# A change to a kernel

A Trainium2 kernel in Tile for eight cores. Each change is traced through the code before it is run; then its result is given, and at the end why.

## The inputs

From the reference program:

~~~python
kernel_name = 'mk_hybrid_d1_jaxref_r8_e5d653'
~~~

The reference program's inputs, by name, type and shape, before any split over the cores:

~~~text
L0_attn_a_x: bfloat16 [4, 1024, 128]
L0_attn_a_qkv_w: bfloat16 [384, 128]
L0_attn_a_qkv_b: bfloat16 [384]
L0_attn_a_out_w: bfloat16 [128, 128]
L0_attn_a_out_b: bfloat16 [128]
L0_attn_b_Wq_down: bfloat16 [128, 1024]
L0_attn_b_Wk_down: bfloat16 [128, 1024]
L0_attn_b_Wv_down: bfloat16 [128, 1024]
L0_attn_b_Wq_up_c: bfloat16 [64, 4]
L0_attn_b_Wq_up_e: bfloat16 [64, 4]
L0_attn_b_Wk_up_c: bfloat16 [64, 4]
L0_attn_b_Wk_up_e: bfloat16 [64, 4]
L0_attn_b_Wv_up: bfloat16 [64, 8]
L0_attn_b_Wc: bfloat16 [128, 128]
L0_ffn_W_exp: bfloat16 [128, 512]
L0_ffn_b_exp: bfloat16 [512]
L0_ffn_up_weights: bfloat16 [9, 256, 2, 2]
L0_ffn_up_bias: bfloat16 [512]
L0_ffn_down_weights: bfloat16 [9, 256, 2, 2]
L0_ffn_W_con: bfloat16 [512, 128]
L0_ffn_b_con: bfloat16 [128]
L0_ffn_down_bias: bfloat16 [128]
~~~

## The kernel

This version passes the check below. Parts that the changes do not touch are left out, as marked.

~~~python
import math
import ml_dtypes
import numpy as np
from concourse import bass, mybir
from concourse.libnrt import (
    TRN2_NUM_CORES_PER_NODE,
    PhysicalAddress,
    get_dma_mask_from_physical,
    logical_to_physical_core_id,
)
from concourse.kernels.custom_comms.operand import DstId, remote_transfer
F32 = mybir.dt.float32
BF = mybir.dt.bfloat16
ALU = mybir.AluOpType
ACTF = mybir.ActivationFunctionType
NODE = TRN2_NUM_CORES_PER_NODE
BF_NP = ml_dtypes.bfloat16
NBS = (3, 2)
CHUNKS = [[0, 1], [2], [3]]
OFFSET = 60.0
ALL8 = ("core_a", "core_b", "hbm")
def input_shard_spec():
    return {
        "L0_attn_b_Wq_down": (None, ALL8),
        "L0_attn_b_Wk_down": (None, ALL8),
        "L0_attn_b_Wv_down": (None, ALL8),
        "L0_ffn_W_exp": (ALL8, None),
        "L0_ffn_W_con": (None, ALL8),
    }
def _bf(a):
    return np.ascontiguousarray(np.asarray(a, dtype=np.float32).astype(BF_NP))
def _consts():
    c = {}
    ident = np.eye(128)
    sel = np.zeros((128, 4, 4, 32))
    sels = np.zeros((128, 4, 4, 32))
    for h in range(16):
        for d in range(8):
            sel[h * 8 + d, h // 4, h % 4, d] = 1
            sels[h * 8 + d, h // 4, h % 4, 8] = 1
    c["sel"] = _bf(np.concatenate([ident, sels.reshape(128, 512), sel.reshape(128, 512)], 1))
    tab = np.zeros((2, 128, 1536))
    dtab = np.zeros((2, 128, 17, 64))
    trig = np.zeros((2, 8, 2, 1024), dtype=np.float32)
    inv = (1.0 / np.float32(10000.0) ** (np.arange(0, 4, 2, dtype=np.float32) / np.float32(4))).astype(np.float32)
    fr = (np.arange(1024, dtype=np.float32)[:, None] * inv[None, :]).astype(np.float32)
    emb = np.concatenate([fr, fr], -1)
    cos, sin = np.cos(emb), np.sin(emb)
    for cc in range(2):
# ... lines 50 to 54 left out
        for j in range(4):
# ... lines 56 to 63 left out
            tab[cc, b + 20, 512:] = -OFFSET
        trig[cc, :4, 0, :] = 1
        trig[cc, 4:, 0, :] = cos[allt].T
        trig[cc, 4:, 1, :] = sin[allt].T
        kj = np.concatenate([64 * cc + np.arange(64), 64 * (1 - cc) + np.arange(64)])
        qi = 64 * cc + np.arange(64)
# ... lines 70 to 73 left out
    c["tab"] = _bf(tab.reshape(256, 1536))
    c["trig"] = np.ascontiguousarray(trig.reshape(16, 2048))
    c["dtab"] = _bf(dtab.reshape(256, 17 * 64))
    cols = np.zeros((128, 8), dtype=np.float32)
# ... lines 78 to 101 left out
def _phys(logical, node):
    return logical_to_physical_core_id(logical, node, trn_type="TRN2")
# ... lines 104 to 121 left out
def kernel(tc, ins, outs):
    nc = tc.nc
    C = _consts()
    dram = {k: nc.inline_tensor(v, name="c_" + k) for k, v in C.items()}
    G8 = [list(range(8))]
    v, sc, pe, gp = nc.vector, nc.scalar, nc.tensor, nc.gpsimd
    from collections import deque
    from contextlib import ExitStack
    es = ExitStack()
    with es:
        cp = es.enter_context(tc.sbuf_pool(name="const", bufs=1))
        wk = es.enter_context(tc.sbuf_pool(name="work", bufs=2))
# ... lines 134 to 137 left out
        def ct(name, shape, dt=BF):
            return cp.tile(shape, dt, name=name)
        def misc(dt=F32):
            return psM.tile([128, 512 if dt == F32 else 1024], dt, name="misc", tag="misc")
        def big(i):
            return psS[i].tile([128, NBS[i], 512], F32, name="S%d" % i, tag="S")
# ... lines 144 to 146 left out
        X = ct("X", [128, 2, 4, 128])
# ... lines 148 to 151 left out
        sc.dma_start(out=sel[:, 0:640], in_=dram["sel"][:, 0:640])
        for s_, eng, pid in ((0, nc.sync, pid_s), (1, sc, pid_a)):
# ... lines 154 to 162 left out
        sc.dma_start(out=brow[:], in_=ins["L0_attn_a_qkv_b"][:].unsqueeze(0))
        cols = ct("cols", [128, 8], F32)
        sc.dma_start(out=cols[:], in_=dram["cols"][:, :])
# ... lines 166 to 202 left out
        trig = ct("trig", [128, 2, 1024], F32)
# ... lines 204 to 213 left out
        WE = ct("WE", [128, 2, 16, 32])
# ... lines 215 to 227 left out
        def ln_stats(src, n, tag):
            st = wk.tile([128, n, 6], F32, name="st" + tag)
            mv = wk.tile([128, n, 2], F32, name="mv" + tag)
            ve = wk.tile([128, n], F32, name="ve" + tag)
            rs = wk.tile([128, n], F32, name="rs" + tag)
            for i in range(n):
                v.bn_stats(st[:, i, :], src[i])
            for i in range(n):
                v.bn_aggr(mv[:, i, :], st[:, i, :])
            v.tensor_scalar(ve[:], mv[:, :, 1], 1e-5, None, ALU.add)
            gp.tensor_tensor(rs[:], ve[:], nhalf[:, 0:n], op=ALU.pow)
            return mv, rs
        def gen_layernorm(src, n, dst, tag):
            mv, rs = ln_stats([src[:, i, :] for i in range(n)], n, tag)
            yield
            for i in range(n):
                v.tensor_scalar(dst[:, i, :], src[:, i, :], mv[:, i, 0:1], rs[:, i : i + 1], ALU.subtract, ALU.mult)
        def to_feature_major(src, n, dst):
            ps = misc(BF)
            for i in range(n):
                pe.transpose(ps[:, i * 128 : (i + 1) * 128], src[:, i, :], ident)
            v.tensor_copy(dst, ps[:, 0 : n * 128])
# ... lines 250 to 260 left out
        ps = misc(BF)
# ... lines 262 to 269 left out
        Z = ct("Z", [128, 2, 4, 2, 64])
        qc = ct("qc", [128, 512])
        prod = ct("prod", [128, 512])
        def norm_half(hf, mv, rs):
            norm_half_b(hf, norm_half_a(hf, mv, rs))
        def norm_half_a(hf, mv, rs):
            xn = wk.tile([128, 2, 2, 128], BF, name="xn")
            nm = wk.tile([128, 2], F32, name="nm")
            v.scalar_tensor_tensor(nm[:], mv[:, 2:4, 0], -1.0, rs[:, 2:4], op0=ALU.mult, op1=ALU.mult)
            for i in range(2):
                v.tensor_scalar(xn[:, 0, i], X[:, 0, 2 * hf + i], mv[:, i, 0:1], rs[:, i : i + 1], ALU.subtract, ALU.mult)
                sc.activation(xn[:, 1, i], X[:, 1, 2 * hf + i], ACTF.Identity, bias=nm[:, i : i + 1], scale=rs[:, 2 + i : 3 + i])
            return xn
        def norm_half_b(hf, xn):
            ps = misc(BF)
            for i in range(4):
                pe.transpose(ps[:, i * 128 : (i + 1) * 128], xn[:, i // 2, i % 2], ident)
            v.tensor_copy(Z[:, hf].rearrange("p k s r -> p s k r"), ps[:, 0:512].rearrange("p (s k r) -> p s k r", s=2, r=64))
        def stats_half(hf):
            return ln_stats([X[:, s_, 2 * hf + i] for s_ in range(2) for i in range(2)], 4, "x")
        def products(hf):
            c0 = 256 * hf
            ps, ps2 = misc(), misc()
            pe.matmul(ps[:, 0:256], wT[:, 0, :], Z[:, hf, :, 0], start=True, stop=True)
            pe.matmul(ps2[:, 0:256], wT[:, 1, :], Z[:, hf, :, 0], start=True, stop=True)
            v.tensor_scalar(qc[:, c0 : c0 + 256], ps[:, 0:256], bcol[:, 4:5], None, ALU.add)
            v.tensor_tensor(prod[:, c0 : c0 + 256], ps2[:, 0:256], qc[:, c0 : c0 + 256], op=ALU.mult)
        def prep_q(g, hf):
            ps = misc()[:, 0:256]
            c0, c1 = 256 * hf, 256 * hf + 256
            pe.matmul(ps, WE[:, 0, 4 * g : 4 * g + 4, :].rearrange("p h e -> p (h e)"), Z[:, hf, :, 0], start=True, stop=False)
            pe.matmul(ps, selsg(g), prod[:, c0:c1], start=False, stop=True)
            v.scalar_tensor_tensor(qlo[g][:, c0:c1], ps, bcol[:, g : g + 1], tab[:, c0:c1], op0=ALU.add, op1=ALU.add)
            v.tensor_scalar(qno[g][:, c0:c1], qlo[g][:, c0:c1], cols[:, 1:2], None, ALU.mult)
            v.tensor_scalar(qup[g][:, c0:c1], qlo[g][:, c0:c1], cols[:, 0:1], None, ALU.mult)
        def prep_k(g, half, h0, h1):
# ... lines 306 to 313 left out
            v.scalar_tensor_tensor(
# ... lines 315 to 318 left out
                op0=ALU.mult,
                op1=ALU.add,
            )
        def value_mm(ps, o, wv, z):
            pe.matmul(ps[:, o : o + 128], z.rearrange("p s r -> p (s r)"), wv, start=True, stop=True, skip_group_check=True)
        def prep_v(hf):
            ps = misc()
            for kb in range(4):
                value_mm(ps, kb * 128, wT[:, 2, :], Z[:, hf, kb])
            v.tensor_copy(vA[:, 4 * hf : 4 * hf + 4, :, 0:8], ps[:].rearrange("p (k h d) -> p k h d", h=16, d=8))
        def gen_prep(g):
            for half in range(2):
                prep_k(g, half, 0, 2)
                yield
            prep_q(g, 0)
            yield
        def gen_prep2():
            products(1)
            yield
            for g in range(4):
                prep_q(g, 1)
                yield
# ... lines 341 to 343 left out
        bvr = ct("bvr", [1, 128])
        gp.tensor_copy(brc[:, 0:512].rearrange("o (h e) -> o h e", h=16)[:, :, 0:8], bsrc[:, 0])
        gp.tensor_copy(brc[:, 512:640].rearrange("o (h d) -> o h d", h=16), bsrc[:, 0])
        gp.tensor_copy(bvr[:].rearrange("o (h d) -> o h d", h=16), bsrc[:, 2])
        for fin in fins:
            gp.memset(fin[:], 1.0)
        gp.memset(vB[:, :, :, 8:9], 1.0)
        bcol = ct("bcol", [128, 6], F32)
        norm_half(0, *mv0)
        xn1 = norm_half_a(1, *mv1)
        ps = misc()
        for t in range(6):
            lt = brc[:, 128 * t : 128 * t + 128] if t < 5 else bvr[:]
            pe.matmul(ps[:, t : t + 1], lt, ones[:, 0:1], start=True, stop=True, skip_group_check=True)
        v.tensor_copy(bcol[:], ps[:, 0:6])
        products(0)
# ... lines 360 to 363 left out
        def gen_start():
            prep_v(0)
            yield
            prep_k(0, 0, 1, 2)
            prep_k(0, 1, 1, 2)
            yield
            prep_v(1)
            yield
        class Part:
            pass
        seq = []
        def make_parts(ci, causal):
            qts = CHUNKS[ci]
            total = sum(min(128, 128 * qt + 128 - 64 * kb) for qt in qts for kb in range(2 * qt + 2)) if causal else 4096
            limit = min(512, -(-total // (-(-total // 512)) // 64) * 64)
# ... lines 379 to 381 left out
            if causal:
                halves = [t for t in todo if t[2] - t[1] == 64]
                todo = [t for t in todo if t not in halves]
                todo.insert(0, halves[0])
                if len(halves) > 1:
                    todo.insert(1 + (limit - 64) // 128, halves[1])
            for kb, lo, hi in todo:
                if True:
                    if used + hi - lo > limit:
                        banks.append((cur, used))
                        cur, used = [], 0
                    assert hi - lo == 128 or not used
                    cur.append((kb, lo, hi, used))
                    used += hi - lo
            banks.append((cur, used))
            info = []
            for slots, w in banks:
                runs, diags = [], []
                for kb, lo, hi, o in slots:
                    for t in range(lo // 64, hi // 64):
                        src = 3 if causal else (1 if t < kb else 2 if t == kb else 0)
                        oo = o + 64 * t - lo
                        r = runs[-1] if runs else None
                        if r and r[0] == kb and r[1] == src and r[3] == 64 * t and r[4] + r[3] - r[2] == oo:
                            r[3] = 64 * t + 64
                        else:
                            runs.append([kb, src, 64 * t, 64 * t + 64, oo])
                        if t == kb:
                            diags.append(oo)
                info.append((slots, w, runs, diags))
            if causal:
                order = [(h, b) for b in range(len(banks)) for h in range(16)]
            else:
                order = [(4 * g + j, b) for g in range(4) for b in range(len(banks)) for j in range(4)]
            parts = []
            while order:
                n = 1
                nb = NBS[len(seq) % 2]
                n = min(nb, len(order))
                p = Part()
                p.ent = [(h, b, info[b]) for h, b in order[:n]]
                order = order[n:]
                p.ci, p.causal, p.q0 = ci, causal, qts[0]
                p.first = p.last = False
                p.need = []
                p.si = len(seq) % 2
                p.pi = len(seq) % 4
                seq.append(p)
                parts.append(p)
            parts[0].first = parts[-1].last = True
            return parts
        def emit_qk(p):
            p.S = big(p.si)
            nr = max(len(e[2][2]) for e in p.ent)
            for ri in range(nr):
                for bi, (h, b, (slots, w, runs, diags)) in enumerate(p.ent):
                    if ri >= len(runs):
                        continue
                    kb, src, lo, hi, o = runs[ri]
                    g, r0 = h // 4, 32 * (h % 4)
                    qop = (qlo, qup, qno, qB)[src][g]
                    kop = (kB if p.causal else kA)[g]
                    pe.matmul(
                        p.S[:, bi, o : o + hi - lo],
                        kop[r0 : r0 + 32, kb].rearrange("p a r -> p (a r)"),
                        qop[r0 : r0 + 32, lo:hi],
                        start=(ri == 0),
                        stop=(ri == len(runs) - 1),
                        skip_group_check=True,
                    )
        def emit_exp(p):
            n = len(p.ent)
            p.P = Ps[p.pi][:, :, 64:576]
            p.P0 = Ps[p.pi]
            i = 0
            while i < n:
                j = i + 1
                w = p.ent[i][2][1]
                while j < n and p.ent[j][2][1] == w:
                    j += 1
                sc.activation(p.P[:, i:j, 0:w], p.S[:, i:j, 0:w], ACTF.Exp)
                i = j
            i = 0
            while i < n:
                j = i + 1
                while j < n and p.ent[j][1] == p.ent[i][1] and p.ent[j][0] == p.ent[j - 1][0] + 1:
                    j += 1
                h0 = p.ent[i][0]
                for o in p.ent[i][2][3]:
                    pd = p.P[:, i:j, o : o + 64]
                    if p.causal:
                        v.tensor_tensor(pd, pd, dtab[:, 16:17, :].to_broadcast([128, j - i, 64]), op=ALU.min)
                    else:
                        v.tensor_tensor(pd, pd, dtab[:, h0 : h0 + j - i, :], op=ALU.mult)
                i = j
        def emit_pv(p, acc):
            vt = vB if p.causal else vA
            jobs = []
            for bi, (h, b, (slots, w, runs, diags)) in enumerate(p.ent):
                for kb, lo, hi, o in slots:
                    jobs.append((any(o <= d < o + hi - lo for d in diags), bi, h, kb, lo, hi, o))
            jobs.sort(key=lambda t: t[0])
            for ji, (_, bi, h, kb, lo, hi, o) in enumerate(jobs):
                qt = lo // 128
                base = ((qt - p.q0) * 16 + h) * 9
                pe.matmul(
                    acc[:, base : base + 9],
                    p.P0[:, bi, o + hi - lo - 64 : o + hi - lo + 64],
                    vt[:, kb, h, :],
                    start=(p.first and ji == 0),
                    stop=False,
                    skip_group_check=True,
                )
        def new_acc():
            acc = psA.tile([128, 512], F32, name="acc", tag="acc")
            return acc
        def normalise(n, acc):
            av = acc[:, 0 : n * 144].rearrange("p (t h e) -> p t h e", t=n, h=16)
            rec = wk.tile([128, n, 16], F32, name="rec")
            v.reciprocal(rec[:], av[:, :, :, 8])
            ao = wk.tile([128, n, 16, 8], BF, name="ao")
            for i in range(n):
                v.tensor_tensor(ao[:, i], av[:, i, :, 0:8], rec[:, i, :].unsqueeze(2).to_broadcast([128, 16, 8]), op=ALU.mult)
            for lim, op in ((1e30, ALU.is_le), (1e-30, ALU.is_ge)):
                v.scalar_tensor_tensor(good[:, 0:n], av[:, :, :, 8], lim, good[:, 0:n], op0=op, op1=ALU.mult)
            return ao
        def gen_project(n, ao, wo, base_x, out_x):
            aT = wk.tile([128, n * 128], BF, name="aT")
            to_feature_major(ao[:].rearrange("p t h d -> p t (h d)"), n, aT[:])
            yield
            ps = misc()
            for i in range(n):
                pe.matmul(ps[:, i * 128 : (i + 1) * 128], aT[:, i * 128 : (i + 1) * 128], wo, start=True, stop=True, skip_group_check=True)
            v.tensor_tensor(out_x, ps[:, 0 : n * 128].rearrange("p (t d) -> p t d", t=n), base_x, op=ALU.add)
        woT = ct("woT", [128, 128])
        xb = ct("xb", [128, 4, 128], F32)
        fb = ct("fb", [128, 128], F32)
        ab = ct("ab", [128, 128], F32)
        def gen_bias():
            ps = misc(BF)
            pe.transpose(ps[:, 0:128], outw[:], ident)
            v.tensor_copy(woT[:], ps[:, 0:128])
            bvb = ct("bvb", [128, 128])
            v.tensor_copy(bvb[:], bcol[:, 5:6].to_broadcast([128, 128]))
            yield
            ps = misc()
            pe.matmul(ps[:, 0:128], ones[:], rows[:, 1, :], start=True, stop=False, skip_group_check=True)
            pe.matmul(ps[:, 0:128], ones[:], rows[:, 2, :], start=False, stop=True, skip_group_check=True)
            v.tensor_copy(fb[:], ps[:, 0:128])
            yield
            ps = misc()
            pe.matmul(ps[:, 0:128], bvb[:], woT[:], start=True, stop=False, skip_group_check=True)
            pe.matmul(ps[:, 0:128], ones[:], rows[:, 0, :], start=False, stop=True, skip_group_check=True)
            v.tensor_copy(ab[:], ps[:, 0:128])
            gp.tensor_tensor(xb[:], X[:, 0], ab[:].unsqueeze(1).to_broadcast([128, 4, 128]), op=ALU.add)
            yield
        F = {}
        def gen_fold():
# ... lines 540 to 561 left out
            yu = wk.tile([128, 4, 17], F32, name="yu")
            v.tensor_copy(yu[:], ps[:, 0:128].rearrange("p (c f) -> p c f", c=4)[:, :, 0:17])
            yd = wk.tile([128, 4, 16], F32, name="yd")
            gp.tensor_copy(yd[:], wcon[:])
            yield
            dco = ct("dco", [128, 2, 9, 4, 2], F32)
            for u in range(2):
                for s in (7, 8):
                    pat = "p (a b) k -> p a b k" if s == 7 else "p (b a) k -> p a b k"
                    d = dco[:, u, s].rearrange(pat, a=2)
                    w = bw2[:, u, s - 7]
                    gp.tensor_copy(d[:, :, :, 0], w[:, :, 0:4:3])
                    for bit in range(2):
                        off = (1 + bit) if u == 0 else (2 - bit)
                        gp.tensor_copy(d[:, :, bit, 1], w[:, :, off])
            for u in range(2):
                ps = misc()
                for s in range(7):
# ... lines 580 to 583 left out
                    for k in range(2):
                        pe.matmul(out[:, :, k], bsel[:, s, 0, :], w0[k], start=True, stop=False, skip_group_check=True)
                        pe.matmul(out[:, :, k], bsel[:, s, 1, :], w1[k], start=False, stop=True, skip_group_check=True)
                v.tensor_copy(dco[:, u, 0:7].rearrange("p s c k -> p (s c k)"), ps[:, 0:56])
                yield
# ... lines 589 to 592 left out
            v.tensor_copy(mine[:, 0:80], ps[:, 0:80])
            v.tensor_scalar(mine[:, 32:64], ps[:, 32:64], 1.0 / math.sqrt(8.0), None, ALU.mult)
            yield
            ys, ws = [yu, yd], (17, 16)
            for step in range(9):
                t1s = []
                for u in range(2):
                    s = step if u == 0 else 8 - step
                    t1 = wk.tile([128, 4, ws[u]], F32, name="t1%d" % u)
                    gp.tensor_tensor(t1[:], ys[u][:], dco[:, u, s, :, 0].unsqueeze(2).to_broadcast([128, 4, ws[u]]), op=ALU.mult)
                    t1s.append(t1)
                yps = []
                for u in range(2):
                    s = step if u == 0 else 8 - step
                    if s < 7:
                        st = 2**s
                        yp = wk.tile([128, 4, ws[u]], F32, name="yp%d" % u)
                        f = lambda t, a, b: t[a:b].rearrange("p c f -> p (c f)")
                        if st < 32:
                            v.stream_shuffle(f(yp, 0, 128), f(ys[u], 0, 128), [i ^ st for i in range(32)])
                        else:
                            for a in range(0, 128, st):
                                b = a ^ st
                                v.tensor_copy(f(yp, a, a + st), f(ys[u], b, b + st))
                        yps.append([(yp[:], slice(0, 4))])
                    elif s == 7:
                        yps.append([(ys[u][:, 1 - c :: 2, :], slice(c, 4, 2)) for c in range(2)])
                    else:
                        yps.append([(ys[u][:, 2 - 2 * c : 4 - 2 * c, :], slice(2 * c, 2 * c + 2)) for c in range(2)])
                yield
                t2s = []
                for u in range(2):
                    s = step if u == 0 else 8 - step
                    t2 = wk.tile([128, 4, ws[u]], F32, name="t2%d" % u)
                    for src, cs in yps[u]:
                        b_ = dco[:, u, s, cs, 1].unsqueeze(2).to_broadcast([128, src.shape[1], ws[u]])
                        v.tensor_tensor(t2[:, cs, :], src, b_, op=ALU.mult)
                    t2s.append(t2)
                for u in range(2):
                    yn = wk.tile([128, 4, ws[u]], F32, name="yn%d" % u)
                    gp.tensor_tensor(yn[:], t1s[u][:], t2s[u][:], op=ALU.add)
                    ys[u] = yn
                yield
# ... lines 636 to 638 left out
            beff = ct("beff", [128, 4], F32)
            ps = misc(BF)
            pe.transpose(ps[:, 0:4], upr[:], ident[0:4, 0:4])
            v.tensor_tensor(beff[:], yu[:, :, 16], ps[:, 0:4], op=ALU.add)
            allw = ct("allw", [128, 8, 208])
            with tc.collective(replica_groups=G8, shared_outs=[allw[:]], sems=1, stream="w") as cc:
                inc = cc.remote_dma_broadcast_einops(allw[:], mine[:], remote_sem=cc.sems[0], repeat="R p f -> S p R f")
                cc.wait_inc(cc.sems[0], inc, acquire=[allw[:]])
            wup = ct("wup", [128, 512])
            part = lambda o: allw[:, :, o : o + 16]
            wdnE = [part(144 + 16 * i) for i in range(4)]
            wupT = ct("wupT", [128, 4, 128])
            wBt = ct("wBt", [128, 4, 128])
            wB = [wBt[:, i, :] for i in range(4)] + [part(64)]
            for w_, o in ((wupT, 80), (wBt, 0)):
                gp.tensor_copy(w_[:].rearrange("p i (r f) -> p i r f", r=8), allw[:, :, o : o + 64].rearrange("p r (i f) -> p i r f", i=4))
            beffh = wk.tile([128, 4], BF, name="beffh")
            v.tensor_copy(beffh[:], beff[:])
            beffT = ct("beffT", [4, 128])
            ps = misc(BF)
            pe.transpose(ps[0:4, 0:128], beffh[:], ident)
            v.tensor_copy(beffT[:], ps[0:4, 0:128])
            F.update(wB=wB, wdnE=wdnE, beff=beff, wup=wup, beffT=beffT[:])
            for _ in range(3):
                yield
            ps = misc(BF)
            for cidx in range(4):
                pe.transpose(ps[:, cidx * 128 : cidx * 128 + 128], wupT[:, cidx, :], ident)
            v.tensor_copy(wup[:], ps[:, 0:512])
            yield
        def gen_ffn(xin, n, out):
            xfb = wk.tile([128, n, 128], F32, name="xfb")
            gp.tensor_tensor(xfb[:], xin, fb[:].unsqueeze(1).to_broadcast([128, n, 128]), op=ALU.add)
            xn = wk.tile([128, n, 128], BF, name="fxn")
            yield from gen_layernorm(xin, n, xn, "f")
            yield
            zf = wk.tile([128, n * 128], BF, name="fz")
            to_feature_major(xn, n, zf[:])
            yield
            hT = wk.tile([128, 4, n * 128], BF, name="hT")
            nc_ = 512 // (128 * n)
            nc_ = 1 if nc_ == 1 else 4 // n
            if n == 1:
                ps = misc()
                for c in range(4):
                    o = slice(c * 128, c * 128 + 128)
                    pe.matmul(ps[:, o], F["beffT"], ident[0:4, c : c + 1].to_broadcast([4, 128]), start=True, stop=False, skip_group_check=True)
                    pe.matmul(ps[:, o], F["wup"][:, o], zf[:], start=False, stop=True, skip_group_check=True)
                yield
                sc.activation(hT[:], ps[:].rearrange("p (c t) -> p c t", c=4), ACTF.Gelu)
            else:
                hp = w1.tile([128, 4, n * 128], F32, name="hp")
            for c in range(0, 4, nc_) if n > 1 else ():
                ps = misc()
                for i in range(nc_):
                    o = i * n * 128
                    pe.matmul(
                        ps[:, o : o + n * 128], F["wup"][:, (c + i) * 128 : (c + i) * 128 + 128], zf[:], start=True, stop=True, skip_group_check=True
                    )
                v.tensor_tensor(
                    hp[:, c : c + nc_, :],
                    ps[:, 0 : nc_ * n * 128].rearrange("p (c t) -> p c t", c=nc_),
                    F["beff"][:, c : c + nc_].unsqueeze(2).to_broadcast([128, nc_, n * 128]),
                    op=ALU.add,
                )
                yield
            if n > 1:
                sc.activation(hT[:], hp[:], ACTF.Gelu)
            yield
            ps = misc()
            for i in range(n):
                for cidx in range(4):
                    pe.matmul(
                        ps[:, i * 128 : i * 128 + 128],
                        hT[:, cidx, i * 128 : i * 128 + 128],
                        F["wdnE"][cidx],
                        start=(cidx == 0),
                        stop=(cidx == 3),
                        skip_group_check=True,
                    )
            v.tensor_tensor(out, ps[:, 0 : n * 128].rearrange("p (t d) -> p t d", t=n), xfb[:], op=ALU.add)
        nC = len(CHUNKS)
        zBo = ct("zBo", [128, 512])
        zB = [ct("zB%d" % i, [128, 2 * len(q), 2, 64]) for i, q in enumerate(CHUNKS)]
        zBt = [ct("zBt%d" % i, [128, 128 * len(q)]) for i, q in enumerate(CHUNKS)]
        x1 = ct("x1", [128, 4, 128], F32)
        x2 = ct("x2", [128, 4, 128], F32)
        x3 = ct("x3", [128, 4, 128], F32)
        xout = ct("xout", [128, 528])
        def rope(z, wi, tc_, ts_, o):
            n = o.shape[-1]
            ps = misc()
            pa, pr = ps[:, 0:256], ps[:, 256:512]
            pe.matmul(pa[:, :n], F["wB"][wi], z, start=True, stop=True, skip_group_check=True)
            pe.matmul(pr[:, :n], F["wB"][wi + 1], z, start=True, stop=True, skip_group_check=True)
            t1 = wk.tile([128, 256], F32, name="rt1")
            t2 = wk.tile([128, 256], F32, name="rt2")
            sh = lambda ap: ap[:, :n] if len(tc_.shape) == 2 else ap[:, :n].rearrange("p (i c r) -> p i c r", c=2, r=64)
            v.tensor_tensor(sh(t1), sh(pa), tc_, op=ALU.mult)
            v.tensor_tensor(sh(t2), sh(pr), ts_, op=ALU.mult)
            v.tensor_tensor(o, t1[:, :n], t2[:, :n], op=ALU.add)
        def gen_middle(ci, ao):
            qts = CHUNKS[ci]
            n = len(qts)
            a, b = qts[0], qts[-1] + 1
            c0, c1 = 128 * a, 128 * b
            w = c1 - c0
            need("bias")
            yield from gen_project(n, ao, woT[:], xb[:, a:b, :], x1[:, a:b, :])
            need("fold")
            yield from gen_ffn(x1[:, a:b, :], n, x2[:, a:b, :])
            xn = wk.tile([128, n, 128], BF, name="fxn")
            yield from gen_layernorm(x2[:, a:b, :], n, xn, "f")
            yield
            to_feature_major(xn, n, zBo[:, c0:c1])
            other = zBt[ci]
            with tc.collective(replica_groups=G8, shared_outs=[other[:]], sems=1, stream="z%d" % ci) as cc:
                for arm in tc.SwitchCoreId([mybir.EngineType.Pool], n=2 * NODE):
                    ne = _send(tc, cc, arm, (arm.logical % 8) ^ 1, zBo[:, c0:c1], other[:])
                cc.wait_inc(cc.sems[0], ne, acquire=[other[:]])
            for s_, z in enumerate((zBo[:, c0:c1], other[:])):
                gp.tensor_copy(zB[ci][:, :, s_], z.rearrange("p (k r) -> p k r", r=64))
            yield
            qcb, kob, ktb = (wk.tile([128, 256], BF, name=nm_)[:, 0:w] for nm_ in ("qcb", "kob", "ktb"))
            rope(zBo[:, c0:c1], 0, trig[:, 0, c0:c1], trig[:, 1, c0:c1], qcb)
            yield
            rope(zBo[:, c0:c1], 2, trig[:, 0, c0:c1], trig[:, 1, c0:c1], kob)
            prb = wk.tile([128, 256], BF, name="prb")
            v.tensor_tensor(prb[:, :w], qcb, kob, op=ALU.mult)
            yield
            ng = 512 // w
            def exp_k(src, half):
                for g in range(0, 4, ng):
                    ps = misc()
                    for i in range(ng):
                        pe.matmul(ps[:, i * w : i * w + w], selg(g + i), src, start=True, stop=True, skip_group_check=True)
                    v.tensor_scalar(
                        kBall[:, g : g + ng, c0 // 64 : c1 // 64, half, :],
                        ps[:].rearrange("p (g k r) -> p g k r", g=ng, r=64),
                        cols[:, 2:3],
                        None,
                        ALU.add,
                    )
                    yield
            yield from exp_k(kob, 0)
            for g in range(0, 4, ng):
                ps = misc()
                for i in range(ng):
                    pe.matmul(ps[:, i * w : i * w + w], selg(g + i), qcb, start=True, stop=False, skip_group_check=True)
                    pe.matmul(ps[:, i * w : i * w + w], selsg(g + i), prb[:, :w], start=False, stop=True, skip_group_check=True)
                v.tensor_scalar(qBall[:, g : g + ng, c0:c1], ps[:].rearrange("p (g q) -> p g q", g=ng), cols[:, 3:4], None, ALU.add)
                yield
            rope(other[:], 2, trig[:, 0, 512 + c0 : 512 + c1], trig[:, 1, 512 + c0 : 512 + c1], ktb)
            yield
            for k0 in range(2 * a, 2 * b, 4):
                k1 = min(k0 + 4, 2 * b)
                ps = misc()
                for kb in range(k0, k1):
                    value_mm(ps, (kb - k0) * 128, F["wB"][4], zB[ci][:, kb - c0 // 64])
                v.tensor_copy(vB[:, k0:k1, :, 0:8], ps[:, 0 : 128 * (k1 - k0)].rearrange("p (k h d) -> p k h d", h=16, d=8))
                yield
            yield from exp_k(ktb, 1)
        def gen_last_project(ci, ao):
            qts = CHUNKS[ci]
            n = len(qts)
            a, b = qts[0], qts[-1] + 1
            yield from gen_project(n, ao, wc[:], x2[:, a:b, :], x3[:, a:b, :])
        def gen_last(ci, a, b):
            n = b - a
            e0, e1 = 128 * a, 128 * b
            if ci == nC - 1:
                e1 += 16
                v.tensor_tensor(xout[:, 512:528], good[:, 0], good[:, 1], op=ALU.mult)
            yield from gen_ffn(x3[:, a:b, :], n, xout[:, 128 * a : 128 * b].rearrange("p (t d) -> p t d", d=128))
            fin = fins[ci == nC - 1]
            with tc.collective(replica_groups=G8, shared_outs=[fin[:]], sems=1, stream="f%d" % ci) as cc:
                for arm in tc.SwitchCoreId([mybir.EngineType.Pool], n=2 * NODE):
                    r = arm.logical % 8
                    _send(tc, cc, arm, 0, xout[:, e0:e1], fin[:, r])
                    if r == 0:
                        lg = arm.logical % NODE
                        node = arm.node_id_4 & 1
                        total = 0
                        for s in range(8):
                            total += bin(get_dma_mask_from_physical(_phys(lg + s, node), _phys(lg, node))).count("1")
                        cc.wait_inc(cc.sems[0], total, acquire=[fin[:]])
            ov = outs[0][:, :, :].rearrange("b (T a c r) d -> c a T r b d", T=4, a=2, c=2, r=64)
            fv = fin[:, :, 0 : n * 128].rearrange("p (b c) (T d) -> p c T b d", c=2, d=128)
            lastc = ci == nC - 1
            for c_ in range(2):
                for a_ in range(2):
                    for T in range(a, b):
                        eng = (nc.sync, sc, nc.sync, gp)[2 * c_ + a_] if lastc else nc.sync
                        eng.dma_start(out=ov[c_, a_, T], in_=fv[64 * a_ : 64 * a_ + 64, c_, T - a])
        lanes = (deque(), deque())
        done = set()
        def step(lane):
            while lanes[lane]:
                name, gen = lanes[lane][0]
                try:
                    next(gen)
                    return True
                except StopIteration:
                    done.add(name)
                    lanes[lane].popleft()
            return False
        def need(name):
            while name not in done:
                (lane,) = [i for i in range(2) if any(q == name for q, _ in lanes[i])]
                step(lane)
        parts = []
        for causal in (False, True):
            for ci in range(nC):
                ps_ = make_parts(ci, causal)
                for p in ps_:
                    if causal:
                        p.need.append("mid%d" % ci)
                    else:
                        if any(sl[0] >= 4 for e in p.ent for sl in e[2][0]):
                            p.need.append("start")
                        for h, _, _ in p.ent:
                            if h >= 4:
                                p.need.append("prep%d" % (h // 4))
                        if ci:
                            p.need.append("prep_q2")
                parts += ps_
        lanes[0].append(("start", gen_start()))
        for g in range(1, 4):
            lanes[0].append(("prep%d" % g, gen_prep(g)))
            if g == 2:
                lanes[0].append(("bias", gen_bias()))
        lanes[0].append(("prep_q2", gen_prep2()))
        lanes[1].append(("fold", gen_fold()))
        emitted = 0
        def ahead(i):
            nonlocal emitted
            while emitted < len(parts) and emitted <= i:
                for nm_ in parts[emitted].need:
                    need(nm_)
                emit_qk(parts[emitted])
                emitted += 1
        ahead(1)
        pending = []
        def flush():
            while pending:
                p = pending.pop(0)
                emit_pv(p, p.acc)
                if p.last:
                    ao = normalise(len(CHUNKS[p.ci]), p.acc)
                    if p.causal:
                        lanes[1].append(("proj%d" % p.ci, gen_last_project(p.ci, ao)))
                        if p.ci == nC - 2:
                            lanes[1].append(("last%d" % p.ci, gen_last(p.ci, 0, CHUNKS[p.ci][-1] + 1)))
                        elif p.ci == nC - 1:
                            lanes[1].append(("last%d" % p.ci, gen_last(p.ci, CHUNKS[p.ci][0], 4)))
                    else:
                        lane = 0 if len(lanes[0]) <= len(lanes[1]) else 1
                        lanes[lane].append(("mid%d" % p.ci, gen_middle(p.ci, ao)))
        for t, p in enumerate(parts):
            if any(q.startswith("mid") and q not in done for q in p.need):
                flush()
            ahead(t)
            if p.first:
                flush()
                acc = new_acc()
            p.acc = acc
            emit_exp(p)
            if t < 2:
                step(0)
            nxt = t + 2
            if nxt < len(parts) and all(q in done or not q.startswith("mid") for q in parts[nxt].need):
                ahead(nxt)
            flush()
            pending.append(p)
            step(0)
            if t >= 2:
                step(1)
        flush()
        while step(0) or step(1):
            pass
        order.close()
        bad = ct("bad", [1, 1], mybir.dt.int32)
        okp = ct("okp", [128, 1])
        onec = ct("onec", [128, 1])
        gp.memset(onec[:], 1.0)
        v.tensor_reduce(okp[:], fins[1][:, :, 512 - cut : 528 - cut], axis=mybir.AxisListType.XY, op=ALU.min)
        ps = misc()
        pe.matmul(ps[0:1, 0:1], okp[:], onec[:], start=True, stop=True)
        v.tensor_scalar(bad[:], ps[0:1, 0:1], 127.5, None, ALU.is_lt)
        flag = nc.values_load(bad[0:1, 0:1], min_val=0, max_val=1)
        def run(gen):
            for _ in gen:
                pass
        def safe_attention(qC, kC, V, causal, O):
            with tc.For_i(0, 16) as h:
                pick = wk.tile([128, 8], BF, name="pick")
                v.tensor_copy(pick[:], ident[:, bass.ds(h * 8, 8)])
                sl = wk.tile([128, 1], F32, name="slope")
                v.tensor_copy(sl[:], slopes[:, bass.ds(h, 1)])
                Vh = wk.tile([128, 8, 8], BF, name="Vh")
                v.tensor_copy(Vh[:], V[:, :, bass.ds(h * 8, 8)])
# ... lines 940 to 944 left out
                Oh = wk.tile([128, 8, 8], BF, name="Oh")
                for i in range(8):
                    S = big(i % 2)
# ... lines 948 to 951 left out
                    sb = w1.tile([128, 1024], F32, name="sb")
                    if causal:
                        v.tensor_tensor(sb[:], Sv, later[:, o : o + 1024], op=ALU.add)
                    else:
                        v.scalar_tensor_tensor(sb[:], far[:, o : o + 1024], sl[:], Sv, op0=ALU.mult, op1=ALU.add)
                    mx = wk.tile([128, 1], F32, name="mx")
                    v.tensor_reduce(mx[:], sb[:], axis=mybir.AxisListType.X, op=ALU.max)
                    v.tensor_scalar(mx[:], mx[:], -1.0, None, ALU.mult)
                    P = w1.tile([128, 1024], BF, name="Ps")
                    den = wk.tile([128, 1], F32, name="den")
                    sc.activation(P[:], sb[:], ACTF.Exp, bias=mx[:], accum_out=den[:])
                    ps = misc(BF)
                    for kb in range(8):
                        pe.transpose(ps[:, 128 * kb : 128 * kb + 128], P[:, 128 * kb : 128 * kb + 128], ident)
                    PT = w1.tile([128, 8, 128], BF, name="PT")
# ... lines 967 to 970 left out
                    v.reciprocal(den[:], den[:])
                    v.tensor_scalar(Oh[:, i, :], po[:, 0:8], den[:], None, ALU.mult)
                v.tensor_copy(O[:, :, bass.ds(h * 8, 8)], Oh[:])
        def safe_z(src, zT):
            for i in range(0, 8, 2):
                xn = wk.tile([128, 2, 128], BF, name="sxn")
                run(gen_layernorm(src[:, i : i + 2, :], 2, xn, "f"))
                to_feature_major(xn, 2, zT[:, 128 * i : 128 * i + 256])
        def safe_values(zT, wv, V):
            for i in range(8):
                ps = misc()
                pe.matmul(ps[:, 0:128], zT[:, 128 * i : 128 * i + 128], wv, start=True, stop=True)
                v.tensor_copy(V[:, i, :], ps[:, 0:128])
        def safe_out(O, wo, src, dst, bias):
            for i in range(0, 8, 2):
                run(gen_project(2, O[:, i : i + 2, :].rearrange("p t (h d) -> p t h d", d=8), wo, src[:, i : i + 2, :], dst[:, i : i + 2, :]))
                if bias is not None:
                    v.tensor_tensor(dst[:, i : i + 2, :], dst[:, i : i + 2, :], bias[:].unsqueeze(1).to_broadcast([128, 2, 128]), op=ALU.add)
        with tc.If(flag != 0):
            far = ct("far", [128, 1920], F32)
            nc.sync.dma_start(out=far[:], in_=dram["far"][:, :])
            later = ct("later", [128, 1920])
            nc.sync.dma_start(out=later[:], in_=dram["later"][:, :])
            qh = ct("qh", [8, 1024])
            kh = ct("kh", [8, 1024])
            slopes = ct("slopes", [128, 16], F32)
            for h in range(16):
                gp.memset(slopes[:, h : h + 1], -(0.5**h))
            xs = ct("xs", [128, 8, 128])
            zT = ct("zT", [128, 1024])
            qC = ct("qC", [128, 1024])
            kC = ct("kC", [128, 1024])
            V = ct("V", [128, 8, 128])
            O = ct("O", [128, 8, 128])
            y = [ct("y%d" % i, [128, 8, 128], F32) for i in range(2)]
            yo = ct("yo", [128, 8, 128])
            with tc.For_i(0, 4) as b:
                nc.sync.dma_start(out=xs[:], in_=x[:, :, :].rearrange("b (i p) d -> b p i d", p=128)[bass.ds(b, 1)].rearrange("o p i d -> (o p) i d"))
                safe_z(xs, zT)
                for c in range(2):
                    cs = slice(512 * c, 512 * c + 512)
                    ps = misc()
                    pe.matmul(ps[:], wT[:, 0, :], zT[:, cs], start=True, stop=True)
                    v.tensor_scalar(qC[:, cs], ps[:], bcol[:, 4:5], None, ALU.add)
                    ps = misc()
                    pe.matmul(ps[:], wT[:, 1, :], zT[:, cs], start=True, stop=True)
                    v.tensor_copy(kC[:, cs], ps[:])
                safe_values(zT, wT[:, 2, :], V)
                safe_attention(qC, kC, V, False, O)
                safe_out(O, woT[:], xs, y[0], ab)
                for i in range(0, 8, 2):
                    run(gen_ffn(y[0][:, i : i + 2, :], 2, y[1][:, i : i + 2, :]))
                safe_z(y[1], zT)
                tv = trig[:].rearrange("p k (c i r) -> p k i c r", c=2, r=64)
                for i in range(0, 8, 2):
                    cs = slice(128 * i, 128 * i + 256)
                    rope(zT[:, cs], 0, tv[:, 0, i : i + 2], tv[:, 1, i : i + 2], qC[:, cs])
                    rope(zT[:, cs], 2, tv[:, 0, i : i + 2], tv[:, 1, i : i + 2], kC[:, cs])
                safe_values(zT, F["wB"][4], V)
# ... lines 1030 to 1037 left out
~~~

## The check

Each version is built for the chip and then run in the instruction-level simulator with its race detector on. The run must end, and the outputs must be finite and agree with the reference within bounds. A version can fail by a data race, a semaphore race, a deadlock, NaN or inf, wrong values, a read of memory that it has not written, or a refusal by the build. The simulator fills memory that was never written with NaN and refuses most reads of bytes that still belong to an earlier tile. Tile gives a tile its slot at its first write; tiles of one tag take their slots in the order in which the code first writes them, while other ready work may be reordered; a deadlock over slots is found when the kernel is built.

## Change 1, to the kernel above

~~~diff
--- before.py
+++ after.py
@@ -17,6 +17,7 @@
 BF_NP = ml_dtypes.bfloat16
 NBS = (3, 2)
 CHUNKS = [[0, 1], [2], [3]]
+PACE = 0.8
 OFFSET = 60.0
 ALL8 = ("core_a", "core_b", "hbm")
 def input_shard_spec():
@@ -426,6 +427,7 @@
                 p.need = []
                 p.si = len(seq) % 2
                 p.pi = len(seq) % 4
+                p.length = sum(e[2][1] for e in p.ent) / 1200.0
                 seq.append(p)
                 parts.append(p)
             parts[0].first = parts[-1].last = True
@@ -666,7 +668,7 @@
                 pe.transpose(ps[:, cidx * 128 : cidx * 128 + 128], wupT[:, cidx, :], ident)
             v.tensor_copy(wup[:], ps[:, 0:512])
             yield
-        def gen_ffn(xin, n, out):
+        def gen_ffn(xin, n, out, hold=lambda: False):
             xfb = wk.tile([128, n, 128], F32, name="xfb")
             gp.tensor_tensor(xfb[:], xin, fb[:].unsqueeze(1).to_broadcast([128, n, 128]), op=ALU.add)
             xn = wk.tile([128, n, 128], BF, name="fxn")
@@ -701,6 +703,8 @@
                     F["beff"][:, c : c + nc_].unsqueeze(2).to_broadcast([128, nc_, n * 128]),
                     op=ALU.add,
                 )
+                yield
+            while hold():
                 yield
             if n > 1:
                 sc.activation(hT[:], hp[:], ACTF.Gelu)
@@ -760,9 +764,25 @@
                 gp.tensor_copy(zB[ci][:, :, s_], z.rearrange("p (k r) -> p k r", r=64))
             yield
             qcb, kob, ktb = (wk.tile([128, 256], BF, name=nm_)[:, 0:w] for nm_ in ("qcb", "kob", "ktb"))
-            rope(zBo[:, c0:c1], 0, trig[:, 0, c0:c1], trig[:, 1, c0:c1], qcb)
-            yield
-            rope(zBo[:, c0:c1], 2, trig[:, 0, c0:c1], trig[:, 1, c0:c1], kob)
+            if n == 1:
+                ps = misc()
+                for i, wi in enumerate((0, 2, 1, 3)):
+                    pe.matmul(ps[:, i * 128 : i * 128 + 128], F["wB"][wi], zBo[:, c0:c1], start=True, stop=True, skip_group_check=True)
+                rt = [wk.tile([128, 2, 128], F32, name="rr%d" % i) for i in range(2)]
+                qk = wk.tile([128, 2, 128], BF, name="qk")
+                for i in range(2):
+                    v.tensor_tensor(
+                        rt[i][:],
+                        ps[:, 256 * i : 256 * i + 256].rearrange("p (k t) -> p k t", k=2),
+                        trig[:, i, c0:c1].unsqueeze(1).to_broadcast([128, 2, 128]),
+                        op=ALU.mult,
+                    )
+                v.tensor_tensor(qk[:], rt[0][:], rt[1][:], op=ALU.add)
+                qcb, kob = qk[:, 0], qk[:, 1]
+            else:
+                rope(zBo[:, c0:c1], 0, trig[:, 0, c0:c1], trig[:, 1, c0:c1], qcb)
+                yield
+                rope(zBo[:, c0:c1], 2, trig[:, 0, c0:c1], trig[:, 1, c0:c1], kob)
             prb = wk.tile([128, 256], BF, name="prb")
             v.tensor_tensor(prb[:, :w], qcb, kob, op=ALU.mult)
             yield
@@ -803,13 +823,13 @@
             n = len(qts)
             a, b = qts[0], qts[-1] + 1
             yield from gen_project(n, ao, wc[:], x2[:, a:b, :], x3[:, a:b, :])
-        def gen_last(ci, a, b):
+        def gen_last(ci, a, b, hold):
             n = b - a
             e0, e1 = 128 * a, 128 * b
             if ci == nC - 1:
                 e1 += 16
                 v.tensor_tensor(xout[:, 512:528], good[:, 0], good[:, 1], op=ALU.mult)
-            yield from gen_ffn(x3[:, a:b, :], n, xout[:, 128 * a : 128 * b].rearrange("p (t d) -> p t d", d=128))
+            yield from gen_ffn(x3[:, a:b, :], n, xout[:, 128 * a : 128 * b].rearrange("p (t d) -> p t d", d=128), hold)
             fin = fins[ci == nC - 1]
             with tc.collective(replica_groups=G8, shared_outs=[fin[:]], sems=1, stream="f%d" % ci) as cc:
                 for arm in tc.SwitchCoreId([mybir.EngineType.Pool], n=2 * NODE):
@@ -828,7 +848,7 @@
             for c_ in range(2):
                 for a_ in range(2):
                     for T in range(a, b):
-                        eng = (nc.sync, sc, nc.sync, gp)[2 * c_ + a_] if lastc else nc.sync
+                        eng = (nc.sync, sc)[a_]
                         eng.dma_start(out=ov[c_, a_, T], in_=fv[64 * a_ : 64 * a_ + 64, c_, T - a])
         lanes = (deque(), deque())
         done = set()
@@ -879,6 +899,7 @@
                 emitted += 1
         ahead(1)
         pending = []
+        now, stepped = 0.0, [-9.0, -9.0]
         def flush():
             while pending:
                 p = pending.pop(0)
@@ -886,11 +907,11 @@
                 if p.last:
                     ao = normalise(len(CHUNKS[p.ci]), p.acc)
                     if p.causal:
-                        lanes[1].append(("proj%d" % p.ci, gen_last_project(p.ci, ao)))
+                        lanes[int(p.ci == nC - 1)].append(("proj%d" % p.ci, gen_last_project(p.ci, ao)))
                         if p.ci == nC - 2:
-                            lanes[1].append(("last%d" % p.ci, gen_last(p.ci, 0, CHUNKS[p.ci][-1] + 1)))
+                            lanes[0].append(("last%d" % p.ci, gen_last(p.ci, 0, CHUNKS[p.ci][-1] + 1, lambda: t < len(parts) - 1)))
                         elif p.ci == nC - 1:
-                            lanes[1].append(("last%d" % p.ci, gen_last(p.ci, CHUNKS[p.ci][0], 4)))
+                            lanes[1].append(("last%d" % p.ci, gen_last(p.ci, CHUNKS[p.ci][0], 4, lambda: False)))
                     else:
                         lane = 0 if len(lanes[0]) <= len(lanes[1]) else 1
                         lanes[lane].append(("mid%d" % p.ci, gen_middle(p.ci, ao)))
@@ -910,12 +931,15 @@
                 ahead(nxt)
             flush()
             pending.append(p)
+            now += p.length
+            for lane in range(2):
+                if (lane == 0 or t >= 2) and now - stepped[lane] >= PACE:
+                    if step(lane):
+                        stepped[lane] = now
+        flush()
+        while lanes[0] or lanes[1]:
+            step(1)
             step(0)
-            if t >= 2:
-                step(1)
-        flush()
-        while step(0) or step(1):
-            pass
         order.close()
         bad = ct("bad", [1, 1], mybir.dt.int32)
         okp = ct("okp", [128, 1])
~~~

### Trace

1. The diff, in order.
   - `PACE = 0.8` is a new constant; `p.length` sums `e[2][1]` over a part's entries, in Python only.
   - `gen_ffn` gains `hold` and a `while hold(): yield` ahead of the n>1 Gelu. Held there: `hp`, `xfb`.
   - `gen_middle`: for n == 1, both ropes go through one `misc` bank, with new tags `rr0`, `rr1`, `qk`.
   - `gen_last` takes `hold`; the output DMAs use `(nc.sync, sc)[a_]`.
   - `proj0`, `proj1` and `last1` move to lane 0; `proj2` and `last2` are in lane 1.
   - Lane steps are paced, and the drain loop alternates lanes.

2. Python scoping. `now += p.length` and `stepped[lane] = now` are in the body of `kernel`, so no nonlocal is needed. The lambda `t < len(parts) - 1` lies inside `flush`, which assigns no `t`, so it reads the kernel's loop variable late. After the loop `t` is `len(parts) - 1`, and the hold is False. `info.append((slots, w, runs, diags))` makes `e[2][1]` the bank width. The safe path calls `gen_ffn` with three arguments and gets `lambda: False`.

3. Can the hold spin for ever? `need(name)` steps a lane until the name is done. It would spin if `last1` stood in front of a wanted name while t is not last. The late wanted names are mid0 to mid2, all appended after non-causal chunks. `last1` is appended after causal chunk 1's last part, and lanes are FIFO, so every mid in lane 0 precedes it. The causal chunk 2 parts need only `mid2`. At the first of them the main loop calls `flush()`, which may append `proj1` and `last1` behind `mid2`, then `ahead(t)` runs `need("mid2")`, which reaches `mid2` first. No later part brings a new name. In the drain, `while lanes[0] or lanes[1]` pops every exhausted generator. The hang closes.

4. Can `need` re-enter a running generator? A mid calls `need("bias")` and `need("fold")`. `bias` is queued in lane 0 ahead of any mid and `fold` in lane 1 ahead of any mid. So an unfinished one always lies in the other lane, and neither calls `need`. Slower stepping does not alter that queue order.

5. Combined rope, chunk 1: a=2, c0=256, c1=384, w=128. The bank is 512 fp32, i.e. 2 KiB. Columns 0–127 hold wB[0]z, 128–255 wB[2]z, 256–383 wB[1]z, 384–511 wB[3]z. Each matmul has `start=True, stop=True`. The Trainium skill's PSUM page says that such a start clears bits over the whole bank, not data; no later matmul accumulates here, so all four products stand.
   `rt[0]` is columns 0–255 viewed as [128,2,128] times `trig[:, 0, 256:384]`; `rt[1]` is columns 256–511 times `trig[:, 1, ...]`. The sum at k=0 is wB[0]z·cos + wB[1]z·sin, which is what `rope(..., 0, ...)` computed for `qcb`; at k=1 it is wB[2], wB[3], as for `kob`. Chunk 2 uses 384:512. Does swapping the order to (0, 2, 1, 3) mispair q and k? The indices just worked show that it does not.

6. Legality there. Each multiply has one PSUM input and one SBUF input, so the limit of one PSUM tensor input for VectorE holds. Output `rt` is fp32 in SBUF; `qk` is bf16 in SBUF. `qcb, kob = qk[:, 0], qk[:, 1]` are [128,128] views with unit inner step, matching `prb[:, :w]` and the matmul uses. The earlier `qcb` and `kob` tiles are created but for n == 1 neither written nor read; a tile takes a slot only at first write. `ktb` is still written by `rope(other[:], ...)` before `exp_k(ktb, 1)`.

7. Slots of the new tags. `qk` lives from the add to the q expansion; at most two mids advance at once, one a lane, and `wk` has bufs=2. `rr0` and `rr1` die within the same step. Growth is 2·(1024+1024+512) = 5120 bytes per partition. The full total cannot be formed from the printed lines; the named large tiles (trig 8 KiB, the q and k operands, the far/later tables) give no sign of closeness to the limit.

8. Does the hold strand a slot? `last1` has n=3; its `hp` is [128,4,384] fp32 in `w1`. The only earlier `hp` on the fast path is mid0's, finished long before; later ones are in the safe block. During the hold, lane 1 gets `proj2` and `last2` only once causal chunk 2 has ended, by when the hold opens. `xfb` and `fxn` then have two users, with two slots. `last2` has n=1 and never writes `hp`. No cycle.

9. `ao` waits in a lane between `normalise` and the first segment of its consumer. With pacing, a causal part of 3×320 columns is 0.8 long and one of 2×320 is 0.53, so a step comes about every one or two parts. By t at causal chunk 2, `ao` of proj0 and proj1 may both wait: two tiles, bufs=2. Could chunk 2's `ao` come third? About ten steps run before it, and proj0 and proj1 consume theirs in the first few, since `mid2` is forced done.

10. `misc` over a yield: only the n == 1 branch of `gen_ffn` keeps `ps` through a yield. The new rope merges two one-bank pieces into one without a yield, so it adds no such tile. In the drain, `last1` takes one for the down projection before `last2` holds one. The count of `psM` buffers is not printed.

11. Moved reads. `last1` reads `x3[:, 0:3]`, written by proj0 and proj1, queued ahead of it in lane 0. `last2` reads `x3[:, 3:4]`, written by proj2 ahead of it in lane 1. `good` reaches `xout[:, 512:528]` at last2's first step, after all `normalise` calls. `last1` sends columns 0–383 while `last2` writes 384–527: disjoint. Streams "f1" and "f2" have separate semaphores, and their order in the code is the same on all cores; the bodies of `_send` are left out.

12. Output DMAs on the scalar queue. On core 0 they wait for `fin` through Pool's `wait_inc`, so ScalarE may stall before last2's Gelu. The other cores' sends into "f1" need nothing that core 0 computes later, so the stall ends. `acquire=[fin[:]]` orders the DMA whichever queue issues it. The destinations differ in c_, a_ or T. Both queues are HWDGE and the copy has no cast, unless `outs` differs from bf16, which the earlier sync and scalar stores would already have met.

13. Weighing. No step found a fault. The riskiest access is the held `hp` and the lane 0 `last1` beside `last2`; the late-bound `t` and FIFO order close it. Residual doubt is over unseen SBUF space and slot counts. The forecast is a pass.

Verdict before the run: it passes the check (chance of passing: 86 in 100).

### Result

The version passed the check.

## Why change 1 passed

A near version read memory that it had not written, or went out of bounds:

~~~text
concourse.bass_interp.WorkerFailure: Worker process crashed during simulation: 1 (exit code 1), 2 (exit code 1), 3 (exit code 1), 4 (exit code 1)
Worker 1 raised RuntimeError: Attempt to read data for sbuf tensor x3_352 (id: 88) accessed memory that's partially uninitialized
(The other workers' errors are in this exception's `raised`, and on stderr.)
~~~

From that version to this one:

~~~diff
--- before.py
+++ after.py
@@ -908,5 +908,5 @@
                     ao = normalise(len(CHUNKS[p.ci]), p.acc)
                     if p.causal:
-                        lanes[1].append(("proj%d" % p.ci, gen_last_project(p.ci, ao)))
+                        lanes[int(p.ci == nC - 1)].append(("proj%d" % p.ci, gen_last_project(p.ci, ao)))
                         if p.ci == nC - 2:
                             lanes[0].append(("last%d" % p.ci, gen_last(p.ci, 0, CHUNKS[p.ci][-1] + 1, lambda: t < len(parts) - 1)))
~~~

The place most exposed is the read of `x3` in `last1`. Its first step traces `gp.tensor_tensor(xfb[:], xin, ...)` and the `bn_stats` over `x3[:, 0:3, :]`. Those three blocks are written only by the last instruction of `proj0` and of `proj1`. Tile orders a read after a write only if the write is traced first, and the generators' steps set that order. Within one lane a generator starts only after the one before it has ended, since `step` pops on `StopIteration`. Only `need` orders one lane against the other, and no `need("proj1")` stands in `gen_last`.

`lanes[int(p.ci == nC - 1)]` gives 0 for p.ci 0 and 1, so both projections stand ahead of `last1` in lane 0, and `proj2` ahead of `last2` in lane 1.

The near version kept `lanes[1]` for every projection while `last1` went to lane 0. At the first part of causal chunk 2, `need("mid2")` steps lane 0, and the step that ends `mid2` runs on into `last1`, while `proj1` makes its write only in its second step. The read was therefore traced ahead of it, and the message says `x3_352` is "partially uninitialized". The unwritten part is likely block 2, from `proj1`; the message does not name the block or the reading instruction. The rule comes from the code's queue order.

On a chip. No chip run of this version is shown, and a pass in the simulator leaves that open.

The trace in hindsight. Step 11 decided it: "written by proj0 and proj1, queued ahead of it in lane 0". That is the very line on which the near version differs. Step 12 is false in "they wait for `fin` through Pool's `wait_inc`": that call executes nothing by default and holds no engine, and this core's later accesses of `fin` wait for the count. Its conclusion stands, since `acquire=[fin[:]]` covers whichever queue reads. The pass settles, for the simulator, the doubts left over SBUF space and `misc` slots, and it bears out step 3 on the hold's ending. Step 7 could not form the total, step 10 lacked the `psM` buffer count, and step 11 left `_send` unseen.

To carry over. When generators are moved between independently stepped queues, check for each tile that its writer stands ahead of its reader in the same queue, or that the reader, or something that always runs before it, asks for the writer by name; moving the reader alone can let its read be traced first.
